# A change to a kernel

A Trainium2 kernel in raw Bass for eight cores. Each change is traced through the code before it is run; then its result is given, and at the end why.

## The inputs

From the reference program:

~~~python
kernel_name = 'mk_macaron_d2_jaxref_2048_c76ac6'
~~~

The reference program's inputs, by name, type and shape, before any split over the cores:

~~~text
L0_attn_x: float32 [8, 2048, 2048]
L0_attn_B: float32 [1024, 2048]
L0_attn_C: float32 [2048, 1024]
L0_attn_D: float32 [2048]
L0_ffn_w_gate_up: float32 [16384, 2048]
L0_ffn_w_down: float32 [2048, 8192]
L1_attn_W_in_x: float32 [512, 2048]
L1_attn_W_in_z: float32 [512, 2048]
L1_attn_conv_w: float32 [512, 1, 4]
L1_attn_conv_b: float32 [512]
L1_attn_W_param: float32 [1152, 512]
L1_attn_W_dt: float32 [32, 128]
L1_attn_b_dt: float32 [32]
L1_attn_A_log: float32 [32, 16]
L1_attn_D: float32 [512]
L1_attn_W_out: float32 [2048, 512]
L1_ffn_select_weight: float32 [8, 2048, 8]
L1_ffn_select_mean_diff: float32 [8, 2048]
L1_ffn_imp_center: float32 [8]
L1_ffn_imp_slope: float32 [8]
L1_ffn_lora_update: float32 [8, 2048, 8]
L1_ffn_lora_degen: float32 [8, 2048, 8]
L1_ffn_bias_w: float32 [8, 2048]
L1_ffn_debias_w: float32 [8, 2048]
~~~

## The kernel

This version passes the check below. Parts that the changes do not touch are left out, as marked.

~~~python
import numpy as np
import concourse.bass as bass
import concourse.mybir as mybir
from concourse.alu_op_type import AluOpType as OP
from concourse.bass_utils import run_bass_kernel_spmd
F32 = mybir.dt.float32
BF16 = mybir.dt.bfloat16
I32 = mybir.dt.int32
AF = mybir.ActivationFunctionType
AX = mybir.AxisListType.X
D = 2048
T = 2048
NK = 16
TC = 512
NW = 6
NW1 = 192
EPS = 1e-5
NC = 34
BYDVE = (0, 3, 6, 9, 12, 15)
BYPOOL = (1, 2, 4, 5, 7, 8, 10, 11, 13, 14)
class Ffn:
    def __init__(self, units, parts, first, c0=0, cn=TC, prev=None):
        self.units = units
        self.parts = parts
        self.nq = len(parts)
        self.first = first
        self.c0, self.cn = c0, cn
        self.prev = prev
        self.nslots = self.nq * 24
        self.n0 = self.m0 = self.g0 = 0
    def jp(self, q, r):
        if self.first:
            if q == 0 and r < 6:
                return r % 3, r // 3
            return 8 * q + r // 2, r % 2
        return 16 * self.parts[q] + r, 0
    def hcol(self, q, r):
        jp, tt = self.jp(q, r)
        return ((jp % 8) * 2 + tt if self.first else r) * TC
    def done2(self, jp):
        return self.n0 + (jp + 4 if jp < 3 else 2 * jp + 2)
    def m_of(self, q, d, tt):
        if self.first:
            return self.m0 + q * 32 + (d // 2) * 4 + tt * 2 + d % 2
        return self.m0 + q * 16 + d
    def before(self, q, d, tt):
        if q > 0:
            return self.m_of(q - 1, d, tt) + 1
        if self.prev is not None:
            return self.prev.m_of(self.prev.nq - 1, d, tt) + 1
        return 0
class Att:
    def __init__(self, unit, a):
        self.units = [unit]
        self.a = a
        self.nslots = 16
        self.g0 = 0
class Unit:
    def __init__(self, X, XB, L):
        self.X = X
        self.XB = XB
        self.L = L
class Task:
    def __init__(self, kind, start, n, **kw):
        self.kind = kind
        self.start = start
        self.n = n
        self.p = kw
class K:
    def __init__(self, nc, dram):
        self.nc = nc
        self.dr = dram
        self.t, self.v, self.s = nc.tensor, nc.vector, nc.scalar
        self.g, self.q = nc.gpsimd, nc.sync
        self.memory()
        self.semaphores()
        self.schedule()
    def memory(self):
        nc = self.nc
        A = nc.alloc_sbuf_tensor
        self.X = [A(f"X{i}", [128, NK * TC], F32) for i in range(3)]
        self.XB = [A(f"XB{i}", [128, NK * TC], BF16) for i in range(3)]
# ... lines 83 to 101 left out
        self.ps = [nc.alloc_psum_tensor(f"ps{i}", [128, 512], F32) for i in range(8)]
        C = self.CON
# ... lines 104 to 126 left out
        wb = ws.ap().bitcast(BF16)
        self.XC = ws[:, 0:2060].rearrange("p (b c) -> p b c", b=4)
        self.UA = ws[:, 2060:4108].rearrange("p (b c) -> p b c", b=4)
        self.XAB = wb[:, 8216:10264].rearrange("p (b c) -> p b c", b=4)
# ... lines 131 to 149 left out
    def semaphores(self):
        S = self.nc.alloc_semaphore
# ... lines 152 to 184 left out
        self.s_sp1, self.s_sp2, self.s_sp, self.s_d1 = S("sp1"), S("sp2"), S("sp"), S("d1")
        self.s_db, self.s_pb, self.s_pc, self.s_ab = S("db"), S("pb"), S("pc"), S("ab")
        self.s_b1, self.s_b2, self.s_sc, self.s_hc = S("b1"), S("b2"), S("sc"), S("hc")
        self.s_y1, self.s_y2, self.s_yb = S("y1"), S("y2"), S("yb")
        self.s_ao, self.s_aadd = S("ao"), S("aadd")
    def schedule(self):
        L = {n: i for i, n in enumerate(
            ["1.0", "1.1", "1.2", "2.0", "2.1", "3.0", "3.1", "2.2", "1.3", "2.3", "3.2", "3.3"])}
        P, Q, R = 0, 1, 2
# ... lines 194 to 214 left out
        def res(p, tt=0):
            return lambda d: (self.s_res, p.m_of(p.nq - 1, d, tt) + 1)
        def ares(p):
            return lambda d: (self.s_ares, 16 * p.a + d + 1)
        def load(i):
            return lambda d: (self.s_xl[i][d // 4], 16)
        def reload(i):
            return lambda d: (self.s_xr[i][d // 4], 16)
        def fadd(F):
            return lambda d: (self.s_fadd, 16 * F + d + 1)
        def aadd(U):
            return lambda d: (self.s_aadd, 16 * U + d + 1)
        def upd(p):
            return (self.s_up, p.n0 + p.nq * 16)
        T_ = []
        def stats(role, added, start, X, XB, ready, free, dps, **kw):
# ... lines 231 to 233 left out
            T_.append(Task("st", start, 16 // dps + (1 if added else 0), pe=1, role=role, X=X, XB=XB,
# ... lines 235 to 238 left out
                           S=self.nstat, guard=list(self.guard), **kw))
            p = T_[-1].p
            p["tail"] = kw.get("U") == 3 or kw.get("F") == 7
            p["xb0"] = 16 * p["kx"] - (8 if kw.get("F") == 7 else 0)
            p["sb"] = (0, 1) if kw.get("U") == 3 else (6, 7)
            if p["tail"]:
                p["beside"] = 4
            return p
        self.guard = []
        def ln(name, start, X, XB, ready, free, dps, dpn):
            p = stats("ln", name not in ("1.0", "1.1", "1.2"), start, X, XB, ready, free, dps,
                      L=L[name])
            T_.append(Task("lnn", start, 1 + 16 // dpn, pe=-1, L=L[name], X=X, XB=XB, dpn=dpn,
                           free=free, added=p["added"], k=p["k"], ks=p["ks"], S=p["S"],
                           sb=p["sb"], tail=False))
            self.guard = [(self.s_xn, 16 * L[name] + 16)]
        def ffn1(F, start, X, XB, ready, free, dps, added):
            p = stats("f", added, start, X, XB, ready, free, dps, F=F)
            T_.append(Task("f", 0, 7, pe=-1, F=F, X=X, XB=XB))
            if added:
                self.guard = [(self.s_fs, 4 * F + 4)]
        def layer1(u, start, X, XB, ready, free, dps, nxt):
            add = u < 3
            ffn1(2 * u, start, X, XB, ready, free, dps, add)
            p = stats("a", add, 0, X, XB, fadd(2 * u), [(self.s_ah, 4 * u + 2)], 4, U=u)
            T_.append(Task("an", 0, 1, pe=-1, added=add, k=p["k"], ks=p["ks"], S=p["S"],
                           sb=p["sb"], tail=p["tail"]))
            T_.append(Task("a", 0, 15, U=u, X=X, XB=XB, xb0=p["xb0"]))
            self.guard = [(self.s_zt, 4 * u + 4)]
            ffn1(2 * u + 1, 0, X, XB, aadd(u), [(self.s_zp, 4 * u + 4)], 4, add)
            T_.append(Task("out", 0, 1, F=2 * u + 1, X=X, u=u, nxt=nxt))
        pro = -14
        ln("1.0", pro, P, 0, load(P), [], 4, 4)
        ln("1.1", pro, Q, 1, load(Q), [], 4, 8)
        T_.append(Task("sel", 5, 4))
        ln("1.2", 16, R, 2, load(R), [(self.s_wst, 32)], 4, 4)
        ln("2.0", f2.g0, P, 0, res(f01, 0), [upd(f01)], 4, 4)
        ln("2.1", f2.g0, Q, 1, res(f01, 1), [upd(f01)], 4, 4)
        T_.append(Task("con", f2.g0 + 40, 8))
        ln("3.0", a0.g0 + 9, P, 0, ares(a0), [(self.s_st, 8)], 2, 2)
        ln("3.1", a1.g0 + 9, Q, 1, ares(a1), [(self.s_st, 16)], 2, 4)
        ln("2.2", g0.g0 + 10, R, 2, res(f2), [upd(f2)], 4, 4)
        T_.append(Task("spill", g0.g0 + 10, 1, L=L["2.2"]))
        layer1(0, g0.g0 + 89, P, 0, res(g0), [upd(g0)], 2, 3)
        ln("1.3", g1.g0 + 64, P, 0, reload(P), [(self.s_ah, 4)], 4, 4)
        layer1(1, g1.g0 + 89, Q, 1, res(g1), [upd(g1)], 2, 2)
        ln("2.3", f3.g0 + 89, P, 0, res(f3), [upd(f3)], 2, 2)
        ln("3.2", a2.g0 + 9, Q, 2, ares(a2), [(self.s_st, 24)], 2, 2)
        ln("3.3", a3.g0 + 11, P, 0, ares(a3), [(self.s_st, 32)], 2, 4)
        layer1(2, g2.g0 + 89, Q, 2, res(g2), [upd(g2)], 2, None)
        layer1(3, g3.g0 + 89, P, 0, res(g3), [upd(g3)], 2, None)
        self.lst_f = {x.p["F"]: 16 * x.p["k"] + 16 for x in T_
                      if x.kind == "st" and x.p["role"] == "f"}
        self.tasks = T_
        self.pro = pro
        self.unit_of_f3 = f3
    def background(self, of, pe=False):
        def begin(task):
            return of[task.kind](task) if task.kind in of else iter(())
        slot = self.pro
        early, done = None, 0
        for i, task in enumerate(self.tasks):
            while slot < task.start:
                yield
                slot += 1
            made = begin(task) if early is None else early
            steps = task.n + (task.p.get("pe", 0) if pe else 0)
            nxt = self.tasks[i + 1] if i + 1 < len(self.tasks) else task
            beside = nxt.p.get("beside", 0) if nxt is not task else 0
            first, early, done = done, None, 0
            for z in range(first, steps):
                next(made, None)
                if steps - z <= beside:
                    if early is None:
                        early = begin(nxt)
                    next(early, None)
                    done += 1
                yield
                slot += 1
            assert next(made, self) is self, task.kind
    def squares(self, p, d):
        if p["tail"]:
            return self.XB[1], d * TC
        return self.SQ, ((16 * p["k"] + d) % 4) * TC
    def copied(self, p, d):
        if p["role"] == "a" and p["tail"]:
            if d % 2:
                return self.s_xba, d // 2 + 1
            return self.s_xb, p["xb0"] + d // 2 + 1
        return self.s_xb, p["xb0"] + d + 1
    def xpb(self, U, b):
        return self.ps[(2, 3, 4, 5)[b] if U == 3 else 4 + b]
    def zpb(self, U, b):
        return self.ps[(6, 7, 2, 3)[b] if U == 3 else 4 + b]
    def fob(self, F, d):
        return 4 + (d % 3 if F >= 6 else d % 4)
    def w_pe(self):
        w = self.wpe
        self.wpe += 1
        slot = w % NW
        if w < NW1:
            self.t.wait_ge(self.s_w[slot], 16 * (w // NW + 1))
        else:
            self.t.wait_ge(self.s_wb[slot], 16 * ((w - NW1) // NW + 1))
        return self.WR[:, slot * 2048:(slot + 1) * 2048]
    def bank(self, b, sem, val):
        if self.bk[b] is not None:
            self.t.wait_ge(*self.bk[b])
        self.bk[b] = (sem, val)
        return self.ps[b]
    def pe(self):
        t = self.t
        self.wpe = 0
        self.wgu = {}
        self.bk = [None] * 8
        t.wait_ge(self.s_con, 5)
        t.transpose(self.ps[4][:, 0:16], self.TM[0:16, 0:128],
                    self.ID[0:16, 0:16]).then_inc(self.s_e16, 1)
        self.bk[4] = (self.s_m16, 1)
        bg = self.background({"st": self.pe_st, "f": self.pe_f, "a": self.pe_a,
                              "sel": self.pe_sel, "con": self.pe_con}, pe=True)
        for _ in range(-self.pro):
            next(bg)
        for p in self.passes:
            for s in range(p.nslots):
                if isinstance(p, Ffn):
                    q, r = divmod(s, 24)
                    if r < 16:
                        self.pe_up(p, q, r)
                    else:
                        self.pe_down(p, q, r - 16)
                elif s < 8:
                    self.pe_state(p, s)
                else:
                    self.pe_cout(p, s - 8)
                next(bg)
        for _ in bg:
            pass
    def pe_up(self, p, q, r):
        t = self.t
        jp, tt = p.jp(q, r)
        n = p.n0 + q * 16 + r
        u = p.units[tt]
        c0, cn = p.c0, p.cn
        XB = self.XB[u.XB]
        if tt == 0:
            self.wgu[jp] = [self.w_pe()]
        wg = self.wgu[jp][0]
        b = (n % 2) * 2
        ps = self.bank(b, self.s_silu, n + 1)
        for k in range(NK):
            if jp == 0:
                t.wait_ge(self.s_xn, 16 * u.L + k + 1)
            mm = t.matmul(ps[:, 0:cn], wg[:, k * 128:(k + 1) * 128],
                          XB[:, k * TC + c0:k * TC + c0 + cn], start=(k == 0), stop=(k == NK - 1))
        mm.then_inc(self.s_gate, 1)
        if tt == 0:
            self.wgu[jp].append(self.w_pe())
        wu = self.wgu[jp][1]
        ps = self.bank(b + 1, self.s_h, n + 1)
        for k in range(NK):
            mm = t.matmul(ps[:, 0:cn], wu[:, k * 128:(k + 1) * 128],
                          XB[:, k * TC + c0:k * TC + c0 + cn], start=(k == 0), stop=(k == NK - 1))
        mm.then_inc(self.s_up, 1)
    def pe_down(self, p, q, j):
        t = self.t
        H = self.H
        nh = p.n0 + (q + 1) * 16
        if p.first:
            w2 = self.w_pe()
            for i, (tt, dd) in enumerate(((0, 0), (0, 1), (1, 0), (1, 1))):
                d = 2 * j + dd
                m = p.m_of(q, d, tt)
                ps = self.bank(m % 4, self.s_res, m + 1)
                if j == 0 and i == 0:
                    t.wait_ge(self.s_h, nh - 1)
# ... lines 415 to 423 left out
        for dd in range(2):
# ... lines 425 to 427 left out
            if d == 0:
                t.wait_ge(self.s_h, nh - 1)
            ps = self.bank(m % 4, self.s_res, m + 1)
            for ib in range(16):
                if d == 0 and ib == 15:
# ... lines 433 to 436 left out
    def pe_state(self, p, nb):
        t = self.t
        u = p.units[0]
        XB = self.XB[u.XB]
        i = p.a * 8 + nb
        w = self.w_pe()
        ps = self.bank(nb % 4, self.s_tanh, i + 1)
        for k in range(NK):
            if nb == 0:
                t.wait_ge(self.s_xn, 16 * u.L + k + 1)
            mm = t.matmul(ps[:], w[:, k * 128:(k + 1) * 128],
                          XB[:, k * TC:(k + 1) * TC], start=(k == 0), stop=(k == NK - 1))
        mm.then_inc(self.s_st, 1)
    def pe_cout(self, p, j):
        t = self.t
        h0 = (p.a % 2) * 8 * TC
        w = self.w_pe()
        for dd in range(2):
            d = 2 * j + dd
            i = p.a * 16 + d
            ps = self.bank(d % 4, self.s_ares, i + 1)
            for nb in range(8):
                if d == 0:
                    t.wait_ge(self.s_tanh, p.a * 8 + nb + 1)
                mm = t.matmul(ps[:], w[:, dd * 1024 + nb * 128: dd * 1024 + (nb + 1) * 128],
                              self.H[:, h0 + nb * TC: h0 + (nb + 1) * TC],
                              start=(nb == 0), stop=(nb == 7))
            mm.then_inc(self.s_at, 1)
    def pe_st(self, task):
        t, p = self.t, task.p
        XB, k = self.XB[p["XB"]], p["k"]
        yield
        if p["role"] == "f":
            yield from self.pe_fst(p)
            return
        if p["added"]:
            for _ in range(16 // p["dps"]):
                yield
            b4 = self.bank(6, self.s_vt, p["S"] + 1)
            t.wait_ge(self.s_sx, 15 * p["ks"] + 15)
            t.matmul(b4[:], self.ONEF[:], self.MT[:], start=True, stop=True).then_inc(self.s_lq, 1)
            b5 = self.bank(7, self.s_vt, p["S"] + 1)
            t.wait_ge(self.s_pq, 15 * k + 15)
            t.matmul(b5[:], self.ONEF[:], self.VT[:], start=True, stop=True).then_inc(self.s_lq, 1)
            return
        b4 = self.bank(p["sb"][0], self.s_vt, p["S"] + 1)
        b5 = self.bank(p["sb"][1], self.s_vt, p["S"] + 1)
        if p["tail"]:
            xw = [self.w_pe(), self.w_pe()]
            xps = [self.bank(2 + b, self.s_xe, 13 + b) for b in range(2)]
        second = p["role"] == "ln" and p["L"] == 1
        if p["S"] == 0:
            t.wait_ge(self.s_con, 5)
        for d in range(16):
            i = 16 * k + d
            if second and d == 0:
                yield
                yield
                yield
            t.wait_ge(*self.copied(p, d))
            t.matmul(b4[:], self.ONES[:], XB[:, d * TC:(d + 1) * TC],
                     start=(d == 0), stop=(d == 15))
            t.wait_ge(self.s_sq, i + 1)
            sq, c = self.squares(p, d)
            t.matmul(b5[:], self.ONES[:], sq[:, c:c + TC],
                     start=(d == 0), stop=(d == 15)).then_inc(self.s_lst, 1)
            if p["tail"]:
                for b in range(2):
                    mm = t.matmul(xps[b][:], xw[b][:, d * 128:(d + 1) * 128],
                                  XB[:, d * TC:(d + 1) * TC], start=(d == 0), stop=(d == 15))
                    if d == 15:
                        mm.then_inc(self.s_xp, 1)
            if d % p["dps"] == p["dps"] - 1 and d < 15 and not second:
                yield
    def pe_fst(self, p):
        t = self.t
        XB, F, k, dps = self.XB[p["XB"]], p["F"], p["k"], p["dps"]
        bs = [self.bank(4, self.s_fc, NC * F + 8), self.bank(5, self.s_fc, NC * F + 8)]
        grp = 4 if p["tail"] else 8
        for d in range(16):
            if not p["added"]:
                i = 16 * k + d
                t.wait_ge(self.s_sq, i + 1)
                sq, c0 = self.squares(p, d)
                for g in range(4):
                    c = c0 + g * 128
                    mm = t.matmul(bs[g // 2][:, 280 + g % 2:281 + g % 2], sq[:, c:c + 128],
                                  self.ONES[:, 0:1], start=(d == 0 and g % 2 == 0), stop=False)
                mm.then_inc(self.s_lst, 1)
            if d % grp == grp - 1:
                if d // grp % (8 // grp) == 0:
                    w = self.w_pe()
                for b in range(d - grp + 1, d + 1):
                    kk = b % 8
                    t.wait_ge(*self.copied(p, b))
                    for g in range(4):
                        c = b * TC + g * 128
                        mm = t.matmul(bs[g // 2][:, (g % 2) * 137:(g % 2) * 137 + 137],
                                      XB[:, c:c + 128], w[:, kk * 137:(kk + 1) * 137],
                                      start=(b == 0 and g % 2 == 0 and p["added"]),
                                      stop=(b == 15 and g % 2 == 1 and not p["added"]))
                if d % 8 == 7:
                    mm.then_inc(self.s_ah, 1)
            if d % dps == dps - 1 and d < 15:
                yield
        if p["added"]:
            yield
            t.wait_ge(self.s_pq, 15 * k + 15)
            for g in range(4):
                t.matmul(bs[g // 2][:, 280 + g % 2:281 + g % 2], self.VT[:, g * 128:(g + 1) * 128],
                         self.ONEF[:, 0:1], start=False, stop=(g % 2 == 1)).then_inc(self.s_fs, 1)
    def pe_sel(self, task):
        t = self.t
        t.wait_ge(self.s_sel, 48)
        b6 = self.bank(6, self.s_cc, 8)
        for k in range(NK):
            mm = t.matmul(b6[:, 0:136], self.ONEF[:], self.WF[:, k], start=(k == 0),
                          stop=(k == NK - 1))
        mm.then_inc(self.s_cw, 1)
        yield
        b7 = self.bank(7, self.s_cc, 3)
        for k in range(NK):
            mm = t.matmul(b7[:, 0:16], self.WF[:, k, 0:128], self.MDF[:, k], start=(k == 0),
                          stop=(k == NK - 1))
        mm.then_inc(self.s_cw, 1)
        t.wait_ge(self.s_cq, 1)
        for k in range(NK):
            mm = t.matmul(b6[:, 140:148], self.ONEF[:], self.SQM[:, k], start=(k == 0),
                          stop=(k == NK - 1))
        mm.then_inc(self.s_cw, 1)
        t.matmul(b6[:, 148:164], self.ONEF[0:1, :], self.CSR, start=True,
                 stop=True).then_inc(self.s_cw, 1)
        yield
        yield
        b7 = self.bank(7, self.s_cc, 9)
        t.wait_ge(self.s_cc, 5)
        t.matmul(b7[:, 0:128], self.ONEF[:], self.DG, start=True, stop=True).then_inc(self.s_cw, 1)
    def pe_con(self, task):
        t = self.t
        b6 = self.bank(6, self.s_nw1, 1)
        for b in range(8):
            w = self.w_pe()
            for k in range(NK):
                mm = t.matmul(b6[:, b:b + 1], w[:, k * 128:(k + 1) * 128], self.ONES[:, 0:1],
                              start=(k == 0), stop=(k == NK - 1))
            mm.then_inc(self.s_w1, 1)
            if b < 7:
                yield
    def pe_f(self, task):
        t, p = self.t, task.p
        F = p["F"]
        yield
        b7 = self.bank(7, *((self.s_cbs, F + 1) if F < 6 else (self.s_fadd, 16 * F + 16)))
        t.wait_ge(self.s_fc, NC * F + 27)
        t.matmul(b7[:], self.ONEF[:], self.CD, start=True, stop=True).then_inc(self.s_cb, 1)
        b6 = self.bank(6, self.s_mz, F + 1)
        t.wait_ge(self.s_fc, NC * F + NC)
        for i in range(4):
            mm = t.matmul(b6[:, i * 128:(i + 1) * 128], self.FX[:, i * 128:(i + 1) * 128],
                          self.ID[:], start=True, stop=True)
        mm.then_inc(self.s_ex, 1)
        for e in range(4):
            yield
            w = self.w_pe()
            t.wait_ge(self.s_mz, F + 1)
            for dd in range(4):
                d = e * 4 + dd
                i = 16 * F + d
                ps = self.bank(self.fob(F, d), self.s_fadd, i + 1)
                t.matmul(ps[:], w[:, dd * 128:(dd + 1) * 128], self.MMX,
                         start=True, stop=True).then_inc(self.s_fo, 1)
    def pe_a(self, task):
        t, p = self.t, task.p
        U, XB = p["U"], self.XB[p["XB"]]
        for b in range(4):
            if U == 3 and b < 2:
                if b:
                    yield
                continue
            w = self.w_pe()
            ps = self.bank(4 + b if U < 3 else 2 + b, self.s_xe, 4 * U + b + 1)
            for k in range(NK):
                if b == 0:
                    t.wait_ge(self.s_xb, p["xb0"] + k + 1)
                mm = t.matmul(ps[:], w[:, k * 128:(k + 1) * 128], XB[:, k * TC:(k + 1) * TC],
                              start=(k == 0), stop=(k == NK - 1))
            mm.then_inc(self.s_xp, 1)
            if b % 2:
                yield
        for b in range(4):
            w = self.w_pe()
            ps = self.bank(4 + b if U < 3 else (6, 7, 2, 3)[b], self.s_ze, 4 * U + b + 1)
            for k in range(NK):
                mm = t.matmul(ps[:], w[:, k * 128:(k + 1) * 128], XB[:, k * TC:(k + 1) * TC],
                              start=(k == 0), stop=(k == NK - 1))
            mm.then_inc(self.s_zp, 1)
            if b % 2:
                yield
        yield
        w = self.w_pe()
        ps = self.bank(4 if U < 3 else 0, self.s_dtc, U + 1)
        for kc in range(4):
            t.wait_ge(self.s_xab, 4 * U + kc + 1)
            mm = t.matmul(ps[:], w[:, kc * 128:(kc + 1) * 128], self.XAB[:, kc],
                          start=(kc == 0), stop=(kc == 3))
        mm.then_inc(self.s_dtp, 1)
        yield
        t.wait_ge(self.s_dtc, U + 1)
        ps = self.bank(5 if U < 3 else 1, self.s_d1, U + 1)
        t.matmul(ps[0:32, :], self.WDT[:], self.DTF, start=True, stop=True).then_inc(self.s_dt, 1)
        yield
        for b in range(4):
            i = 4 * U + b
            w = self.w_pe()
            ps = self.bank(4 + (3 * b + 1) % 4, self.s_b1, i + 1)
            for kc in range(4):
                mm = t.matmul(ps[:], w[:, kc * 128:(kc + 1) * 128], self.XAB[:, kc],
                              start=(kc == 0), stop=(kc == 3))
            mm.then_inc(self.s_pb, 1)
            ps = self.bank(4 + (3 * b + 2) % 4, self.s_y1, i + 1)
            for kc in range(4):
                mm = t.matmul(ps[:], w[:, 512 + kc * 128: 512 + (kc + 1) * 128],
                              self.XAB[:, kc], start=(kc == 0), stop=(kc == 3))
            mm.then_inc(self.s_pc, 1)
            ps = self.bank(4 + (3 * b) % 4, self.s_b2, i + 1)
            t.wait_ge(self.s_d1, U + 1)
            t.matmul(ps[:], self.EHN[:, b * 128:(b + 1) * 128], self.DL,
                     start=True, stop=True).then_inc(self.s_db, 1)
            yield
        for e in range(4):
            w = self.w_pe()
            if U == 3 and e == 0:
                pss = [self.bank(d, self.s_aadd, 16 * U + d + 1) for d in range(4)]
                for kc in range(4):
                    t.wait_ge(self.s_yb, 4 * U + kc + 1)
                    for d in range(4):
                        mm = t.matmul(pss[d][:], w[:, d * 512 + kc * 128: d * 512 + (kc + 1) * 128],
                                      self.YB[:, kc], start=(kc == 0), stop=(kc == 3))
                        if kc == 3:
                            mm.then_inc(self.s_ao, 1)
                yield
                continue
            for dd in range(4):
                d = 4 * e + dd
                i = 16 * U + d
                ps = self.bank((4 if U < 3 else 0) + d % 4, self.s_aadd, i + 1)
                for kc in range(4):
                    if d == 0:
                        t.wait_ge(self.s_yb, 4 * U + kc + 1)
                    mm = t.matmul(ps[:], w[:, dd * 512 + kc * 128: dd * 512 + (kc + 1) * 128],
                                  self.YB[:, kc], start=(kc == 0), stop=(kc == 3))
                mm.then_inc(self.s_ao, 1)
            if e < 3:
                yield
    def act(self):
        s = self.s
        s.wait_ge(self.s_con, 5)
        bg = self.background({"st": self.act_st, "lnn": self.act_lnn, "an": self.act_lnn,
                              "f": self.act_f, "a": self.act_a, "sel": self.act_sel})
        for _ in range(-self.pro):
            next(bg)
        for p in self.passes:
            for sl in range(p.nslots):
                if isinstance(p, Ffn):
                    q, r = divmod(sl, 24)
                    if r < 16:
                        self.act_silu(p.n0 + q * 16 + r, p.cn)
                elif sl < 8:
                    self.act_tanh(p, sl)
                next(bg)
        for _ in bg:
            pass
    def act_silu(self, n, cn):
        s = self.s
        s.wait_ge(self.s_gate, n + 1)
        if n >= 2:
            s.wait_ge(self.s_h, n - 1)
        s.activation(self.TG[:, (n % 2) * TC:(n % 2) * TC + cn], self.ps[(n % 2) * 2][:, 0:cn],
                     AF.Silu).then_inc(self.s_silu, 1)
    def act_tanh(self, p, nb):
        s = self.s
        h0 = (p.a % 2) * 8 * TC
        s.wait_ge(self.s_st, p.a * 8 + nb + 1)
        s.activation(self.H[:, h0 + nb * TC: h0 + (nb + 1) * TC], self.ps[nb % 4][:],
                     AF.Tanh).then_inc(self.s_tanh, 1)
    def act_st(self, task):
        s, p = self.s, task.p
        X, k = self.X[p["X"]], p["k"]
        if p["tail"]:
            s.wait_ge(self.s_ah, 8)
            s.wait_ge(self.s_lst, 16 * k)
# ... lines 728 to 736 left out
        for d in range(16):
# ... lines 738 to 746 left out
            else:
                if i >= 4 and not p["tail"]:
                    s.wait_ge(self.s_lst, i - 3)
                sq, c = self.squares(p, d)
                s.activation(sq[:, c:c + TC], X[:, d * TC:(d + 1) * TC],
                             AF.Square).then_inc(self.s_sq, 1)
                if p["role"] == "a" and p["tail"] and d % 2:
                    s.activation(self.XB[p["XB"]][:, d * TC:(d + 1) * TC],
                                 X[:, d * TC:(d + 1) * TC], AF.Copy).then_inc(self.s_xba, 1)
            if d % p["dps"] == p["dps"] - 1 and d < 15:
                yield
    def act_lnn(self, task):
        s, i = self.s, task.p["S"]
        if task.p["tail"]:
            self.act_table(AF.Ln)
        s.wait_ge(self.s_vt, i + 1)
        s.activation(self.VT[:], self.VT[:], AF.Ln, bias=self.EPSC).then_inc(self.s_ln, 1)
        s.wait_ge(self.s_ln, i + 1)
        s.activation(self.VT[:], self.VT[:], AF.Exp, scale=-0.5).then_inc(self.s_r, 1)
        yield
    def act_table(self, func):
        self.s.activation(self.DUM, self.ONEF[:, 0:1], func)
    def act_sel(self, task):
        s, dr = self.s, self.dr
        s.wait_ge(self.s_sel, 48)
        s.activation(self.SQM, self.MDF[:, :, 0:8], AF.Square).then_inc(self.s_cq, 1)
        yield
        yield
        s.wait_ge(self.s_cc, 2)
        for h in range(2):
            s.dma_start(out=dr["selupd_b"][h],
                        in_=self.WC[:, h * 1096:(h + 1) * 1096]).then_inc(self.s_wst, 16)
        yield
    def act_f(self, task):
        s, F = self.s, task.p["F"]
        if F >= 6:
            self.act_table(AF.Ln)
        s.wait_ge(self.s_fc, NC * F + 5)
        s.activation(self.R4, self.V4, AF.Ln, bias=self.EPSC).then_inc(self.s_fl, 1)
        s.wait_ge(self.s_fl, F + 1)
        s.activation(self.R4, self.R4, AF.Exp, scale=-0.5).then_inc(self.s_fr, 1)
        if F >= 6:
            self.act_table(AF.Sigmoid)
        s.wait_ge(self.s_fc, NC * F + 18)
        s.activation(self.G, self.Z, AF.Sigmoid).then_inc(self.s_g, 1)
        yield
        yield
        s.wait_ge(self.s_cb, F + 1)
        s.activation(self.CB, self.ps[7][:], AF.Copy).then_inc(self.s_cbs, 1)
        s.wait_ge(self.s_ex, F + 1)
        s.activation(self.MMX, self.ps[6][:], AF.Copy).then_inc(self.s_mz, 1)
    def act_a(self, task):
        s, U = self.s, task.p["U"]
        if U == 0:
            s.wait_ge(self.s_par, 16 * 6)
            s.activation(self.ACOL, self.ALOG, AF.Exp).then_inc(self.s_ac0, 1)
            s.wait_ge(self.s_ac0, 1)
            s.mul(self.ACOL, self.ACOL, -1.0).then_inc(self.s_ac, 1)
        yield
        yield
        self.act_u(U, 0)
        yield
        yield
        self.act_u(U, 1)
        yield
        s.wait_ge(self.s_dtp, U + 1)
        s.activation(self.DTF, self.ps[4 if U < 3 else 0][:], AF.Copy).then_inc(self.s_dtc, 1)
        yield
        SP = self.SP
        if U == 3:
            self.act_table(AF.Exp)
        s.wait_ge(self.s_dt, U + 1)
        s.activation(SP, self.ps[5 if U < 3 else 1][0:32, :], AF.Abs,
                     bias=self.BDT).then_inc(self.s_sp1, 1)
        s.wait_ge(self.s_sp1, U + 1)
        s.activation(SP, SP, AF.Exp, scale=-1.0).then_inc(self.s_sp2, 1)
        s.wait_ge(self.s_sp2, U + 1)
        s.activation(SP, SP, AF.Ln, bias=self.ONEF[0:32, 0:1]).then_inc(self.s_sp, 1)
        for b in range(4):
            yield
            i = 4 * U + b
            s.wait_ge(self.s_db, i + 1)
            if b >= 2:
                s.wait_ge(self.s_sc, i - 1)
            if b == 0 and U == 0:
                s.wait_ge(self.s_ac, 1)
            s.activation(self.XC[:, b % 2, 0:512], self.ps[4 + (3 * b) % 4][:], AF.Exp,
                         scale=self.ACOL[:, b:b + 1]).then_inc(self.s_ab, 1)
            if b == 0:
                for z in range(4):
                    s.wait_ge(self.s_zt, 4 * U + z + 1)
                    s.activation(self.ZS[:, z], self.ZT[z], AF.Silu).then_inc(self.s_z, 1)
    def act_u(self, U, e):
        s = self.s
        for b in (2 * e, 2 * e + 1):
            s.wait_ge(self.s_cvv, 16 * U + 8 * e + 7 + b % 2)
            s.activation(self.XAB[:, b], self.UA[:, b], AF.Silu,
                         bias=self.CVB[:, b:b + 1]).then_inc(self.s_xab, 1)
        for b in (2 * e, 2 * e + 1):
            s.activation(self.UA[:, b], self.UA[:, b], AF.Silu,
                         bias=self.CVB[:, b:b + 1]).then_inc(self.s_ua, 1)
    def dve(self):
        v = self.v
        v.wait_ge(self.s_e16, 1)
        v.tensor_copy(self.M16[:], self.ps[4][:, 0:16]).then_inc(self.s_m16, 1)
        bg = self.background({"st": self.dve_st, "lnn": self.dve_lnn, "an": self.dve_an,
                              "f": self.dve_f, "a": self.dve_a, "sel": self.dve_sel,
                              "con": self.dve_con})
        for _ in range(-self.pro):
            next(bg)
        for p in self.passes:
            for sl in range(p.nslots):
                if isinstance(p, Ffn):
                    q, r = divmod(sl, 24)
                    if r < 16:
                        self.dve_h(p, q, r)
                    else:
                        self.dve_res(p, q, r - 16)
                elif sl < 8:
                    self.dve_dx(p, sl)
                else:
                    self.dve_ares(p, sl - 8)
                next(bg)
        for _ in bg:
            pass
    def dve_h(self, p, q, r):
        v = self.v
        n = p.n0 + q * 16 + r
        v.wait_ge(self.s_silu, n + 1)
        v.wait_ge(self.s_up, n + 1)
        c = p.hcol(q, r)
        cn = p.cn
        v.tensor_tensor(self.H[:, c:c + cn], self.TG[:, (n % 2) * TC:(n % 2) * TC + cn],
                        self.ps[(n % 2) * 2 + 1][:, 0:cn], OP.mult).then_inc(self.s_h, 1)
    def dve_res(self, p, q, j):
        v = self.v
        for tt in range(len(p.units)):
            for dd in range(2):
                d = 2 * j + dd
                m = p.m_of(q, d, tt)
                c = d * TC + p.c0
                x = self.X[p.units[tt].X][:, c:c + p.cn]
                v.wait_ge(self.s_dn, m + 1)
                if p.before(q, d, tt):
                    v.wait_ge(self.s_res, p.before(q, d, tt))
                v.scalar_tensor_tensor(x, self.ps[m % 4][:, 0:p.cn], 0.5, x, OP.mult,
                                       OP.add).then_inc(self.s_res, 1)
    def dve_dx(self, p, nb):
        v = self.v
        u = p.units[0]
        X, XB = self.X[u.X], self.XB[u.XB]
        v.wait_ge(self.s_par, 16 * 6)
        for d in (2 * nb, 2 * nb + 1):
            v.wait_ge(self.s_xn, 16 * u.L + d + 1)
            x = X[:, d * TC:(d + 1) * TC]
            if p.a == 2:
                v.wait_ge(self.s_xr[1][d // 4], 16)
            v.scalar_tensor_tensor(x, XB[:, d * TC:(d + 1) * TC], self.DC0[:, d:d + 1], x,
                                   OP.mult, OP.add).then_inc(self.s_dx, 1)
    def dve_ares(self, p, j):
        v = self.v
        X = self.X[p.units[0].X]
        for d in (2 * j, 2 * j + 1):
            i = p.a * 16 + d
            x = X[:, d * TC:(d + 1) * TC]
            v.wait_ge(self.s_dx, i + 1)
            v.wait_ge(self.s_at, i + 1)
            v.tensor_tensor(x, self.ps[d % 4][:], x, OP.add).then_inc(self.s_ares, 1)
    def dve_st(self, task):
        v, p = self.v, task.p
        X, XB, k = self.X[p["X"]], self.XB[p["XB"]], p["ks"]
        MT = self.MT[:]
# ... lines 919 to 926 left out
        for d in range(16):
            v.wait_ge(*p["ready"](d))
            x = X[:, d * TC:(d + 1) * TC]
            if copy and not (p["role"] == "a" and p["tail"] and d % 2):
                v.tensor_copy(XB[:, d * TC:(d + 1) * TC], x).then_inc(self.s_xb, 1)
            if add and d == 1:
# ... lines 933 to 938 left out
    def dve_mv(self, p):
        v, i = self.v, p["S"]
        MT, VT = self.MT[:], self.VT[:]
# ... lines 942 to 952 left out
    def dve_an(self, task):
        self.dve_mv(task.p)
        self.v.wait_ge(self.s_r, task.p["S"] + 1)
        yield
    def dve_lnn(self, task):
        v, p = self.v, task.p
        L, X, XB = p["L"], self.X[p["X"]], self.XB[p["XB"]]
# ... lines 960 to 974 left out
    def dve_sub(self, L, X, d):
        if d > 1:
            self.v.wait_ge(self.s_xn, 16 * L + d - 1)
        self.v.tensor_tensor(self.TM[:, (d % 2) * TC:(d % 2 + 1) * TC], X[:, d * TC:(d + 1) * TC],
                             self.MT[:], OP.subtract).then_inc(self.s_tmp, 1)
    def dve_sel(self, task):
# ... lines 981 to 984 left out
        WC = self.WC.rearrange("p (k c) -> p k c", k=16)
# ... lines 986 to 1005 left out
    def dve_con(self, task):
        v = self.v
        for _ in range(7):
            yield
        v.wait_ge(self.s_w1, 8)
        v.tensor_single_scalar(self.NW1, self.ps[6][:, 0:8], -1.0, OP.mult).then_inc(self.s_nw1, 1)
    def dve_f(self, task):
        v, p = self.v, task.p
        F, X = p["F"], self.X[p["X"]]
# ... lines 1015 to 1025 left out
        def four(a):
            return a.unsqueeze(2)
# ... lines 1028 to 1038 left out
        FX = self.FX.rearrange("p (g c) -> p g c", g=4)
        v.memset(FX[:, :, 8:64], 0.0).then_inc(c, 1)
        def per(a):
            return a.rearrange("p (g n) -> p g n", n=8)
        def each(a):
            return a.unsqueeze(1).to_broadcast([128, 4, 8])
        def wide(a):
            return a.unsqueeze(2).to_broadcast([128, 4, 8])
# ... lines 1047 to 1060 left out
        SQN = self.SQN.rearrange("p (g c) -> p g c", g=4)
# ... lines 1062 to 1131 left out
    def dve_xe(self, U, b):
        v = self.v
        x = self.XC[:, b, 3:515]
        v.wait_ge(self.s_xp, 4 * U + b + 1)
        v.scalar_tensor_tensor(x, self.MT[:], self.NW1[:, b:b + 1], self.xpb(U, b)[:], OP.mult,
                               OP.add).then_inc(self.s_xe, 1)
        v.wait_ge(self.s_xe, 4 * U + b + 1)
        v.tensor_tensor(x, x, self.VT[:], OP.mult).then_inc(self.s_xc, 1)
    def dve_ze(self, U, b):
        v = self.v
        z = self.ZT[b]
        v.wait_ge(self.s_zp, 4 * U + b + 1)
        v.scalar_tensor_tensor(z, self.MT[:], self.NW1[:, 4 + b:5 + b], self.zpb(U, b)[:], OP.mult,
                               OP.add).then_inc(self.s_ze, 1)
        v.wait_ge(self.s_ze, 4 * U + b + 1)
        v.tensor_tensor(z, z, self.VT[:], OP.mult).then_inc(self.s_zt, 1)
    def dve_conv(self, U, e):
        v, XC, UA = self.v, self.XC, self.UA
        k0 = 16 * U + 8 * e
        for b in (2 * e, 2 * e + 1):
            v.wait_ge(self.s_xc, 4 * U + b + 1)
            v.tensor_scalar(UA[:, b], XC[:, b, 3:515], self.CVW[:, b * 4 + 3: b * 4 + 4],
                            None, OP.mult).then_inc(self.s_cvv, 1)
        for k in (2, 1, 0):
            for b in (2 * e, 2 * e + 1):
                v.wait_ge(self.s_cvv, k0 + 2 * (2 - k) + b % 2 + 1)
                v.scalar_tensor_tensor(UA[:, b], XC[:, b, k:k + 512],
                                       self.CVW[:, b * 4 + k: b * 4 + k + 1], UA[:, b],
                                       OP.mult, OP.add).then_inc(self.s_cvv, 1)
    def dve_a(self, task):
        v, p = self.v, task.p
        U, X = p["U"], self.X[p["X"]]
        XC, UA = self.XC, self.UA
        HALO = self.HALO[:].rearrange("p (b c) -> p b c", b=4)
        if U > 0:
            v.wait_ge(self.s_hs, U)
        if U == 0:
            v.wait_ge(self.s_nw1, 1)
            v.wait_ge(self.s_par, 16 * 6)
        v.tensor_copy(XC[:, :, 0:3], HALO).then_inc(self.s_halo, 1)
        self.dve_xe(U, 0)
        self.dve_xe(U, 1)
        yield
        v.wait_ge(self.s_halo, U + 1)
        self.dve_conv(U, 0)
        yield
        self.dve_xe(U, 2)
        self.dve_xe(U, 3)
        yield
        self.dve_conv(U, 1)
        v.tensor_copy(HALO, XC[:, :, 512:515]).then_inc(self.s_hs, 1)
        yield
        self.dve_ze(U, 0)
        self.dve_ze(U, 1)
        yield
        self.dve_ze(U, 2)
        if U < 3:
            self.dve_ze(U, 3)
        yield
        v.wait_ge(self.s_sp1, U + 1)
        v.tensor_scalar(self.DL, self.ps[5 if U < 3 else 1][0:32, :], self.BDT, 0.0, OP.add,
                        OP.max).then_inc(self.s_d0, 1)
        v.wait_ge(self.s_d0, U + 1)
        v.wait_ge(self.s_sp, U + 1)
        v.tensor_tensor(self.DL, self.DL, self.SP, OP.add).then_inc(self.s_d1, 1)
        if U == 3:
            self.dve_ze(U, 3)
        yield
        BU, HS = XC[:, 2, 0:512], XC[:, 3, 0:512]
        for b in range(4):
            i = 4 * U + b
            db, pb, pc = (self.ps[4 + (3 * b + z) % 4] for z in range(3))
            v.wait_ge(self.s_hs, U + 1)
            v.wait_ge(self.s_pb, i + 1)
            v.wait_ge(self.s_ua, i + 1)
            if b > 0:
                v.wait_ge(self.s_yb, i)
            v.tensor_tensor(BU, pb[:], UA[:, b], OP.mult).then_inc(self.s_b1, 1)
            v.wait_ge(self.s_b1, i + 1)
            v.wait_ge(self.s_ab, i + 1)
            v.tensor_tensor(BU, db[:], BU, OP.mult).then_inc(self.s_b2, 1)
            v.wait_ge(self.s_b2, i + 1)
            if U > 0:
                v.wait_ge(self.s_hc, i - 3)
            v.tensor_tensor_scan(HS, XC[:, b % 2, 0:512], BU,
                                 0.0 if U == 0 else self.HC[:, b:b + 1],
                                 OP.mult, OP.add).then_inc(self.s_sc, 1)
            v.wait_ge(self.s_sc, i + 1)
            if U < 3:
                v.tensor_copy(self.HC[:, b:b + 1], HS[:, 511:512]).then_inc(self.s_hc, 1)
            v.wait_ge(self.s_pc, i + 1)
            v.tensor_tensor(BU, pc[:], HS, OP.mult).then_inc(self.s_y1, 1)
            v.wait_ge(self.s_y1, i + 1)
            v.scalar_tensor_tensor(BU, UA[:, b], self.DCOL[:, b:b + 1], BU, OP.mult,
                                   OP.add).then_inc(self.s_y2, 1)
            v.wait_ge(self.s_y2, i + 1)
            v.wait_ge(self.s_z, 4 * U + 4)
            v.tensor_tensor(self.YB[:, b], BU, self.ZS[:, b], OP.mult).then_inc(self.s_yb, 1)
            yield
        for d in range(16):
            i = 16 * U + d
            x = X[:, d * TC:(d + 1) * TC]
            v.wait_ge(self.s_ao, i + 1)
            v.tensor_tensor(x, self.ps[(4 if U < 3 else 0) + d % 4][:], x,
                            OP.add).then_inc(self.s_aadd, 1)
            if d % 4 == 3 and d < 15:
                yield
    def pool(self):
        g, dr = self.g, self.dr
        it = self.VT.ap().bitcast(I32)
        it2 = self.MT.ap().bitcast(I32)
        g.memset(self.ONES[:], 1.0).then_inc(self.s_c0b, 1)
        g.memset(self.ONEF[:], 1.0).then_inc(self.s_c0b, 1)
        g.memset(self.RST[:], 1.0).then_inc(self.s_c0b, 1)
        g.memset(self.EPSC, EPS).then_inc(self.s_c0b, 1)
        g.memset(self.HALO[:], 0.0).then_inc(self.s_c0b, 1)
        g.iota(it[0:32, 0:512], [[0, 1], [0, 1], [-1, 32], [0, 16]],
               base=0, channel_multiplier=1).then_inc(self.s_c0b, 1)
        g.iota(it2[:, 0:128], [[-1, 128]], base=0, channel_multiplier=1).then_inc(self.s_c0b, 1)
        g.iota(it2[0:16, 128:256], [[0, 1], [0, 1], [-1, 16], [0, 8]],
               base=0, channel_multiplier=1).then_inc(self.s_c0b, 1)
        g.wait_ge(self.s_c0b, 8)
        g.memset(self.RST[:].rearrange("p (a b) -> p a b", b=8)[:, :, 0:1],
                 0.0).then_inc(self.s_con, 1)
        g.tensor_single_scalar(self.EHN[:], it[0:32, 0:512], 0.0,
                               OP.is_equal).then_inc(self.s_con, 1)
        g.tensor_single_scalar(self.ID[:], it2[:, 0:128], 0.0,
                               OP.is_equal).then_inc(self.s_con, 1)
        g.tensor_single_scalar(self.TM[0:16, 0:128], it2[0:16, 128:256], 0.0,
                               OP.is_equal).then_inc(self.s_con, 1)
        g.wait_ge(self.s_con, 4)
        g.memset(self.HC[:], 0.0).then_inc(self.s_con, 1)
        g.dma_start(out=self.WDT[:], in_=dr["wdt"]).then_inc(self.s_parc, 16)
# ... lines 1265 to 1291 left out
    def w_pool(self, w, src, rel):
        g = self.g
        slot = w % NW
        for sem, val in self.rel[slot]:
            g.wait_ge(sem, val)
        dst = self.WR[:, slot * 2048:(slot + 1) * 2048]
        if len(src.shape) == 3:
            dst = dst.rearrange("p (a b) -> p a b", a=src.shape[1])
        g.dma_start(out=dst, in_=src).then_inc(self.s_w[slot], 16)
        self.rel[slot] = [rel, (self.s_ws[slot], 16 * (w // NW + 1))]
# ... lines 1302 to 1318 left out
    NCAST = 8 * 3 + 12 + 1
    def pool_st(self, task):
        g, p = self.g, task.p
        k = p["k"]
        VT = self.VT[:]
# ... lines 1324 to 1337 left out
    def pool_f(self, task):
        g, p = self.g, task.p
        F, X = p["F"], self.X[p["X"]]
        yield
        yield
        for e in range(4):
            yield
            for d in range(4 * e, 4 * e + 4):
                if d in BYPOOL:
                    x = X[:, d * TC:(d + 1) * TC]
                    g.wait_ge(self.s_cbs, F + 1)
                    g.tensor_tensor(x, x, self.CB, OP.mult).then_inc(self.s_tp, 1)
    def pool_out(self, task):
        g, p, dr = self.g, task.p, self.dr
        F, i, u = p["F"], p["X"], p["u"]
        X = self.X[i]
# ... lines 1354 to 1373 left out
    def pool_spill(self, task):
        g, dr, L = self.g, self.dr, task.p["L"]
        g.wait_ge(self.s_xn, 16 * L + 16)
        for c in range(4):
            g.dma_start(out=dr["x2s"][:, c * 2048:(c + 1) * 2048],
                        in_=self.X[2][:, c * 2048:(c + 1) * 2048]).then_inc(self.s_spill[c], 16)
        for c in range(4):
            g.wait_ge(self.s_spill[c], 16)
        yield
# ... lines 1383 to 1461 left out
    def sp_landed(self):
        w = self.wsp
        self.wsp += 1
        slot = w % NW
        self.q.wait_ge(self.s_w[slot], 16 * (w // NW + 1))
        return self.WR[:, slot * 2048:(slot + 1) * 2048], slot
    def sp_stored(self, w1):
        if w1 > self.w1max:
            self.q.wait_ge(self.s_ws[w1 % NW], 16 * (w1 // NW + 1))
            self.w1max = w1
    w1max = -1
    def w_sp(self, src, cols, rel):
        q = self.q
        slot = self.wsp % NW
        self.wsp += 1
        for sem, val in self.rel[slot]:
            q.wait_ge(sem, val)
        q.dma_start(out=self.WR[:, slot * 2048: slot * 2048 + cols],
                    in_=src).then_inc(self.s_wb[slot], 16)
        self.rel[slot] = [rel]
    def sp_con(self, task):
        self.q.wait_ge(self.s_cast, 16 * self.NCAST)
        for b in range(8):
            self.w_sp(self.dr["wxz_b"][b], 2048, (self.s_w1, b + 1))
            if b < 7:
                yield
    def sp_st(self, task):
        p = task.p
        if p["role"] == "a" and p["tail"]:
            yield
            for b in range(2):
# ... lines 1493 to 1496 left out
        for d in range(16):
            if d % 8 == (3 if p["tail"] else 7):
                if p["F"] == 0 and d == 7:
                    self.q.wait_ge(self.s_wst, 32)
# ... lines 1501 to 1504 left out
    def sp_f(self, task):
        dr, F = self.dr, task.p["F"]
        yield
        for e in range(4):
            yield
            self.w_sp(dr["dgnb_b"][e], 512, (self.s_fo, 16 * F + 4 * e + 4))
    def sp_a(self, task):
        dr, U = self.dr, task.p["U"]
# ... lines 1513 to 1532 left out
    def build(self):
        self.s_c0b = self.nc.alloc_semaphore("c0b")
        self.pe()
        self.act()
        self.dve()
        self.pool()
        self.sp()
def build_fused():
    nc = bass.Bass("TRN2", target_bir_lowering=False)
    DT = nc.dram_tensor
# ... lines 1543 to 1561 left out
def _host_weight_maps(inputs):
    def a(name):
        return np.asarray(inputs[name])
    def c(x):
        return np.ascontiguousarray(x)
# ... lines 1567 to 1575 left out
    mu = a("L1_ffn_select_mean_diff").T.reshape(16, 128, 8)
    db = a("L1_ffn_debias_w").T.reshape(16, 128, 8)
    selmu = c(np.concatenate([selw, updw, mu], axis=2).transpose(1, 0, 2)).reshape(128, 2176)
    mudb = c(np.concatenate([mu, db], axis=2).transpose(1, 0, 2)).reshape(128, 256)
    dgn = a("L1_ffn_lora_degen").transpose(0, 2, 1).reshape(64, 2048)
    bias = a("L1_ffn_bias_w")
# ... lines 1582 to 1605 left out
_PROG = {}
def kernel(**inputs):
    wmap = _host_weight_maps(inputs)
    x = np.asarray(inputs["L0_attn_x"])
    if "nc" not in _PROG:
        _PROG["nc"] = build_fused()
    in_maps = [dict(wmap, res_in=np.ascontiguousarray(x[b].T)) for b in range(8)]
    out = run_bass_kernel_spmd(_PROG["nc"], in_maps, core_ids=list(range(8)))
    return np.stack([out.results[b]["res_out"].T for b in range(8)]).astype(np.float32)
~~~

## The check

Each version is built for the chip and then run in the instruction-level simulator with its race detector on. The run must end, and the outputs must be finite and agree with the reference within bounds. A version can fail by a data race, a semaphore race, a deadlock, NaN or inf, wrong values, a read of memory that it has not written, or a refusal by the build. The simulator fills memory that was never written with NaN and refuses most reads of bytes that still belong to an earlier tile.

## Change 1, to the kernel above

~~~diff
--- before.py
+++ after.py
@@ -330,6 +330,8 @@
         return self.ps[(2, 3, 4, 5)[b] if U == 3 else 4 + b]
     def zpb(self, U, b):
         return self.ps[(6, 7, 2, 3)[b] if U == 3 else 4 + b]
+    def lpb(self, U, i):
+        return 4 + i % 4 if U < 3 else (4, 5, 6, 7, 2, 3)[i % 6]
     def fob(self, F, d):
         return 4 + (d % 3 if F >= 6 else d % 4)
     def w_pe(self):
@@ -500,10 +502,11 @@
             sq, c = self.squares(p, d)
             t.matmul(b5[:], self.ONES[:], sq[:, c:c + TC],
                      start=(d == 0), stop=(d == 15)).then_inc(self.s_lst, 1)
-            if p["tail"]:
+            if p["tail"] and d % 4 == 3:
                 for b in range(2):
-                    mm = t.matmul(xps[b][:], xw[b][:, d * 128:(d + 1) * 128],
-                                  XB[:, d * TC:(d + 1) * TC], start=(d == 0), stop=(d == 15))
+                    for kk in range(d - 3, d + 1):
+                        mm = t.matmul(xps[b][:], xw[b][:, kk * 128:(kk + 1) * 128],
+                                      XB[:, kk * TC:(kk + 1) * TC], start=(kk == 0), stop=(kk == 15))
                     if d == 15:
                         mm.then_inc(self.s_xp, 1)
             if d % p["dps"] == p["dps"] - 1 and d < 15 and not second:
@@ -648,17 +651,17 @@
         for b in range(4):
             i = 4 * U + b
             w = self.w_pe()
-            ps = self.bank(4 + (3 * b + 1) % 4, self.s_b1, i + 1)
+            ps = self.bank(self.lpb(U, 3 * b + 1), self.s_b1, i + 1)
             for kc in range(4):
                 mm = t.matmul(ps[:], w[:, kc * 128:(kc + 1) * 128], self.XAB[:, kc],
                               start=(kc == 0), stop=(kc == 3))
             mm.then_inc(self.s_pb, 1)
-            ps = self.bank(4 + (3 * b + 2) % 4, self.s_y1, i + 1)
+            ps = self.bank(self.lpb(U, 3 * b + 2), self.s_y1, i + 1)
             for kc in range(4):
                 mm = t.matmul(ps[:], w[:, 512 + kc * 128: 512 + (kc + 1) * 128],
                               self.XAB[:, kc], start=(kc == 0), stop=(kc == 3))
             mm.then_inc(self.s_pc, 1)
-            ps = self.bank(4 + (3 * b) % 4, self.s_b2, i + 1)
+            ps = self.bank(self.lpb(U, 3 * b), self.s_b2, i + 1)
             t.wait_ge(self.s_d1, U + 1)
             t.matmul(ps[:], self.EHN[:, b * 128:(b + 1) * 128], self.DL,
                      start=True, stop=True).then_inc(self.s_db, 1)
@@ -830,12 +833,14 @@
                 s.wait_ge(self.s_sc, i - 1)
             if b == 0 and U == 0:
                 s.wait_ge(self.s_ac, 1)
-            s.activation(self.XC[:, b % 2, 0:512], self.ps[4 + (3 * b) % 4][:], AF.Exp,
+            s.activation(self.XC[:, b % 2, 0:512], self.ps[self.lpb(U, 3 * b)][:], AF.Exp,
                          scale=self.ACOL[:, b:b + 1]).then_inc(self.s_ab, 1)
             if b == 0:
                 for z in range(4):
                     s.wait_ge(self.s_zt, 4 * U + z + 1)
                     s.activation(self.ZS[:, z], self.ZT[z], AF.Silu).then_inc(self.s_z, 1)
+                if U == 3:
+                    self.act_table(AF.Exp)
     def act_u(self, U, e):
         s = self.s
         for b in (2 * e, 2 * e + 1):
@@ -1200,7 +1205,7 @@
         BU, HS = XC[:, 2, 0:512], XC[:, 3, 0:512]
         for b in range(4):
             i = 4 * U + b
-            db, pb, pc = (self.ps[4 + (3 * b + z) % 4] for z in range(3))
+            db, pb, pc = (self.ps[self.lpb(U, 3 * b + z)] for z in range(3))
             v.wait_ge(self.s_hs, U + 1)
             v.wait_ge(self.s_pb, i + 1)
             v.wait_ge(self.s_ua, i + 1)
~~~

### Trace

1. Hunks in order.
   - `lpb(U, i)` is new: banks 4 to 7 for U < 3, the cycle (4,5,6,7,2,3) for U = 3.
   - In `pe_st`, the tail's xz matmuls into banks 2 and 3 run in groups of four chunks at d = 3, 7, 11, 15. They touch `xps`, `xw`, XB and `s_xp`.
   - In `pe_a`, the three loop banks come from `lpb`, with releases `s_b1`, `s_y1`, `s_b2`.
   - In `act_a`, the Exp reads its bank through `lpb`. An extra `act_table(AF.Exp)` follows the ZS Silus for U = 3.
   - In `dve_a`, `db, pb, pc` come from `lpb`.

2. `lpb` for U < 3. `4 + i % 4 if U < 3 else ...` parses as `(4 + i % 4) if U < 3`. For b = 2, 3b+1 = 7 gives bank 7, and the old `4 + (3 * b + 1) % 4` also gave 7. Units 0 to 2 are unchanged.

3. `lpb` for U = 3, (db, pb, pc) by b. b=0 uses i = 0,1,2: banks 4,5,6. b=1 uses 3,4,5: banks 7,2,3. b=2 uses 6,7,8, mod 6 giving 0,1,2: banks 4,5,6. b=3 uses 9,10,11: banks 7,2,3. PE, ACT and DVE all index with 3b, 3b+1 and 3b+2, so writer and readers name the same bank.

4. Grouped xz matmuls. Question: does chunk kk get read before it is copied? At d = 3 the loop covers kk = 0..3, and iterations 0 to 3 have each executed `t.wait_ge(*self.copied(p, d))` on the PE queue: even chunks on `s_xb`, odd ones on `s_xba`. The same holds for kk = 4..7 at d = 7 and kk = 12..15 at d = 15. `start=(kk == 0)` occurs once per bank, and `stop` falls at kk = 15. The groups in banks 0, 1, 2 and 3 are open together, but in four separate banks, so no start flag clears another group's written-bits.

5. `s_xp` after grouping. At d = 15 the b = 0 run ends with kk = 15 and increments to 13; then b = 1 increments to 14. TensorE matmuls complete in program order, as the Trainium skill's TensorE page states, so each value stands for its finished bank. `dve_xe(3, 0)` waits 13 and reads `xpb` bank 2; `dve_xe(3, 1)` waits 14 and reads bank 3. The numbers match.

6. The xz matmuls now run up to three chunks later. Could something overwrite XB[0] or the `xw` slots first? The next copy into XB belongs to F = 7, whose free list is `[(self.s_zp, 4 * u + 4)]`, that is 16. PE raises `s_zp` only after these matmuls in its queue. The lines of `sp_st` that refill slots are left out, but the diff leaves the `s_xp` counts and the order of `w_pe` calls alone. `s_lst` already preceded the same chunk's xz matmul, and the tail's squares go to XB[1], one column block per d, which the xz matmuls do not read.

7. PE bank waits entering the loop at U = 3. The recorded releases are: bank 4 `s_xe` 15 and bank 5 `s_xe` 16 (xz b = 2, 3); banks 6, 7, 2, 3 `s_ze` 13 to 16; bank 0 `s_dtc` 4; bank 1 `s_d1` 4.
   - b=0: pb on bank 5 waits xe 16, pc on bank 6 waits ze 13, db on bank 4 waits xe 15.
   - b=1: pb on bank 2 waits ze 15, pc on bank 3 waits ze 16, db on bank 7 waits ze 14.

   Each is the last reader of the bank. ZT is read from SBUF afterwards, so no later z reader of PSUM remains.

8. Does ze 16 arrive without the loop? DVE runs `self.dve_ze(U, 3)` after the `s_d1` add and before its b loop. It needs `s_zp` 16, raised before dt on PE, and `s_d1` needs `s_sp`, fed by `s_dt`, also earlier. PE at b = 1 therefore waits on work that does not depend on b = 1, and no cycle forms.

9. Reuse in the loop.
   - b=2: bank 5 waits `s_b1` 13, bank 6 `s_y1` 13, bank 4 `s_b2` 13.
   - b=3: bank 2 waits `s_b1` 14, bank 3 `s_y1` 14, bank 7 `s_b2` 14.

   The db bank has two readers, ACT's Exp and DVE's multiply. DVE waits `s_ab` i+1 before that multiply, so `s_b2` covers both reads, and the two engines do not read the bank at once. DVE reaches b2 of b=0 from PE's b=0 work and ACT's first Exp, so these waits resolve.

10. PE can now run b = 1 before DVE finishes b = 0. Lost ordering is checked through the operands: XAB, EHN and DL are only read in this loop, and DL was finished at `s_d1`. ACT's write to XC[:, b % 2] for b ≥ 2 still waits `s_sc` i-1. DVE's BU and HS reuse still waits `s_yb`. Nothing relied on the dropped bank waits.

11. The out matmuls at e = 0 take banks 0 to 3. `bank` now waits `s_dtc` 4, `s_d1` 4, `s_b1` 16 and `s_y1` 16. The last two come from b = 3, whose three PE results are already issued. DVE reaches y1 without any out matmul, so this closes. The PSUM reads by DVE at b = 3 are also finished before these writes.

12. F = 7 starts beside the last four steps of this task. With 14 yields, z = 11 runs e = 0 plus the empty first step of the statistics, and z = 12 runs e = 1 and then `pe_fst`. Banks 4 and 5 wait `s_b2` 15 and `s_b1` 15, from b = 2. Later, F = 7's bank 6 waits `s_y1` 15 and bank 7 `s_b2` 16. `e = 1..3` use banks 0 to 3, so the two tasks do not share banks.

13. The main passes also use banks 0 to 3. Question: can pass slots meet the new use? U = 3's layer starts at `g3.g0+89`, with the F = 6 statistics and its f task ahead of it. The left-out schedule lines define g3, but z and out already used banks 2 and 3, and every PE writer passes through the one `bk` table.

14. The new `act_table(AF.Exp)` writes DUM from ONEF, as the existing calls do; Exp is already used there. The previous DUM write in `act_a` lies behind the waits on `s_sp1` and `s_sp2`, raised by later ACT instructions. The Trainium skill's TensorE page gives ACT strict FIFO. No other printed line reads DUM. It sits after the four Silus and delays only b = 1's Exp; DVE at b = 0 needs `s_z` 16, already raised.

15. Operand legality: DVE's products still take one PSUM input each (`pb` or `db` or `pc`), ACT reads PSUM, and matmul outputs are [128, 512] fp32, one bank. No allocation grows.

16. Weighing: no fault appeared. The riskiest new access is PE's b = 1 write of pc into bank 3 after z block 3, closed by the recorded `(s_ze, 16)`; next is the out matmul's reuse of banks 2 and 3, closed by `s_b1` 16 and `s_y1` 16. The forecast is that the version passes.

Verdict before the run: it passes the check (chance of passing: 94 in 100).

### Result

The version passed the check.

## Why change 1 passed

A near version failed with a data race:

~~~text
RaceCondition: Single-core race (core 0)
READ(XB1) without proper synchronization with prior op WRITE(XB1) which is Activation instruction #1035, but this READ is only synchronized with Activation instructions through #1034.
Prior Instruction I-35072 : ACT Activation out=[dt.bfloat16@XB1_set+2048:[[8192, 128], [1, 512]]] in=[dt.float32@X0_set+2048:[[8192, 128], [1, 512]], 0, 1, 0] func=ActivationFunctionType.Square  update:S[sq]++1
[cut]
~~~

From that version to this one:

~~~diff
--- before.py
+++ after.py
@@ -505,7 +505,7 @@
             if p["tail"] and d % 4 == 3:
                 for b in range(2):
-                    for k in range(d - 3, d + 1):
-                        mm = t.matmul(xps[b][:], xw[b][:, k * 128:(k + 1) * 128],
-                                      XB[:, k * TC:(k + 1) * TC], start=(k == 0), stop=(k == 15))
+                    for kk in range(d - 3, d + 1):
+                        mm = t.matmul(xps[b][:], xw[b][:, kk * 128:(kk + 1) * 128],
+                                      XB[:, kk * TC:(kk + 1) * TC], start=(kk == 0), stop=(kk == 15))
                     if d == 15:
                         mm.then_inc(self.s_xp, 1)
~~~

The easiest place to break was the new inner loop in `pe_st`. That function sets `XB, k = self.XB[p["XB"]], p["k"]`, and every outer trip computes `i = 16 * k + d` for `t.wait_ge(self.s_sq, i + 1)`. This version's loop variable is `kk`, so `k` keeps the task's number. That wait orders the matmul on `sq` behind ACT's Square. The grouped reads are safe as well: `copied(p, d)` has been awaited for all four chunks before d = 3, 7, 11 or 15 issues them.

The near version looped over `k`. After d = 3, `k` was 3, so at d = 4 the wait was for 16·3 + 4 + 1 = 53 instead of 16·p["k"] + 5. The message fits: the unprotected Square writes XB1 at offset 2048 = 4·512, chunk 4, where `squares` puts the tail's d = 4. The reader is likely the `b5` matmul. It was ordered only through #1034, likely the odd-chunk copy of d = 3 behind `s_xba`; Square #1035 came next.

The deciding rule, Python's rebinding of a local name, comes from the code. The value of p["k"] is set in left-out lines; the race implies that 53 was too low. The later wrong waits, such as 16·7 + 8 + 1 = 121 at d = 8, were not run.

On a chip. No chip run of this version is shown, and a pass in the simulator leaves that open.

The trace in hindsight. The forecast was right. Steps 4 to 6 decided the grouped matmuls and steps 7 to 12 the bank rotation; their counts recompute. The gap is that no step asked whether the inner loop leaves `k` intact for `i = 16 * k + d`, where the near version broke. Step 14 is false in "delays only b=1's Exp": ACT is strict FIFO, so the Exps of b = 2 and 3 and later ACT work stand behind it too, harmlessly. Steps 6 and 13 rest partly on left-out lines (`sp_st`, `schedule`); the pass settles, in the simulator, the doubts about slot refills and pass overlap.

To carry over. When a change adds an inner loop to a function that computes semaphore wait values from a local, check that the loop variable does not rebind that local for later trips.
